# A change to a kernel

A Trainium2 kernel in raw Bass for eight cores. Each change is traced through the code before it is run; then its result is given, and at the end why.

## The inputs

From the reference program:

~~~python
kernel_name = 'mk_hybrid_d1_jaxref_r8_e373a1'
~~~

The reference program's inputs, by name, type and shape, before any split over the cores:

~~~text
L0_attn_a_x: float32 [2, 1024, 128]
L0_attn_a_W_q: float32 [128, 1024]
L0_attn_a_W_k: float32 [128, 1024]
L0_attn_a_W_v: float32 [128, 1024]
L0_attn_a_content_bias: float32 [16, 64]
L0_attn_a_relative_bias: float32 [16, 64]
L0_attn_a_W_rel: float32 [64, 64]
L0_attn_a_b_rel: float32 [64]
L0_attn_a_W_o: float32 [1024, 128]
L0_attn_a_b_o: float32 [128]
L0_attn_b_w_qkv: float32 [128, 384]
L0_attn_b_b_qkv: float32 [384]
L0_attn_b_w_out: float32 [128, 128]
L0_attn_b_b_out: float32 [128]
L0_ffn_W_r: float32 [128, 128]
L0_ffn_W_k: float32 [128, 128]
L0_ffn_W_v: float32 [128, 128]
L0_ffn_mu_r: float32 [128]
L0_ffn_mu_k: float32 [128]
~~~

## The kernel

This version passes the check below. Parts that the changes do not touch are left out, as marked.

~~~python
from contextlib import ExitStack
import numpy as np
import concourse.bass as bass
from concourse import mybir
P = 128
E = 128
NB, NT = 2, 1024
CORES = 8
QUARTERS = CORES // NB
OWN = NT // QUARTERS
NQ = OWN + 1
BLK = NT // P
H, D = 16, 64
NP_ = H // 2
CH = 512
CB = CH // P
NC = NT // CH
HALO = 16
SUB = 32
WIN = SUB + 2 * HALO
NW = CH // SUB
DELTAS = 2 * HALO + 1
RELW = DELTAS * H
HALVES = 2
HH = H // HALVES
HALFW = DELTAS * HH
CK = CH + 2 * HALO
KH = CK // 2
HB, DB = 16, 8
ROWG = 4
QUADS = HB // ROWG
ACT_ROWS = ROWG - 1
STEPS_B = QUADS * BLK
EPS = 1e-5
INF = 10000.0
SCALE = 1.0 / float(np.sqrt(np.float32(H * D)))
UNITS = [(0, 4), (4, 2), (6, 2)]
UNIT_SLOTS = [(0, 4), (3, 2), (0, 3)]
KEY_BLOCKS = [1, 2, 3, 4, 5, 0, 6, 7]
KEY_POS = [(0, 3), (3, 2), (5, 3)]
KEY_SLOTS = [(0, 3), (3, 2), (0, 3)]
SLOTS = 5
OWN_BLOCK = 1
FIRST_Q = OWN_BLOCK * P - 1
R_BANKS = ((2, 5, 0, 1), (6, 3, 4, 5))
R_LATE = {4: 3, 5: 0, 6: 5, 7: 3}
# ... lines 47 to 53 stand in the diff
EARLY_SLOTS = 7
LATE_SLOTS = 5
ALL_ACT = (7, 8)
FOURTH = {0: 3, 1: 2, 2: 3, 3: 2, 4: 3}
ALU = mybir.AluOpType
ACT = mybir.ActivationFunctionType
AX = mybir.AxisListType
F32 = mybir.dt.float32
BF16 = mybir.dt.bfloat16
FOLD = [("w_rel", P), ("enc", DELTAS), ("rb_t", H), ("brel", 1)]
BAND = [("wq", H * D), ("wk", H * D), ("cb_pair", NP_)]
VALUE = [("wv_t", NP_ * E), ("wo", NP_ * E)]
REST = [("bo", E), ("bout", E), ("wr_t", E), ("wk_t", E), ("wv2_t", E), ("mu", 2), ("wqkv", 3 * E), ("wq_swap", E),
        ("bkv", 2 * E), ("bq", 2), ("rot_cos", BLK * DB), ("rot_sin", BLK * DB), ("wout", NP_ * E),
        ("cos_q", NQ), ("sin_q", NQ), ("keep", BLK), ("has_prev", 1), ("in_quad", QUADS)]
def columns(fields):
    at, found = 0, {}
    for name, width in fields:
        found[name] = slice(at, at + width)
        at += width
    return found, at
def constants():
    inv = (1.0 / np.float32(10000.0) ** (np.arange(0, D, 2, dtype=np.float32) / np.float32(D))).astype(np.float32)
# ... lines 77 to 79 left out
def band_mask(turn):
# ... lines 81 to 84 left out
    return np.where(ok, 0.0, -INF / SCALE).reshape(BLK, P, WIN).transpose(1, 0, 2).astype(np.float32)
# ... lines 86 to 89 left out
def layouts(i):
# ... lines 91 to 94 left out
    rows = lambda t: t.reshape(BLK, P, DB).transpose(1, 0, 2).reshape(P, BLK * DB)
# ... lines 96 to 100 left out
    whole = {
        "w_rel": np.tile(a["L0_attn_a_W_rel"], (2, 2)), "enc": np.tile(const["enc"], (2, 1)),
        "rb_t": np.tile(a["L0_attn_a_relative_bias"].T, (2, 1)), "brel": np.tile(a["L0_attn_a_b_rel"][:, None], (2, 1)),
        "wq": a["L0_attn_a_W_q"], "wk": a["L0_attn_a_W_k"], "cb_pair": a["L0_attn_a_content_bias"].reshape(NP_, P).T,
# ... lines 105 to 114 left out
    shared = {"fold": pack(FOLD, whole), "band": pack(BAND, whole), "value": pack(VALUE, whole),
              "wq_t": pairs_t(a["L0_attn_a_W_q"]), "ident": const["ident"]}
    maps = []
    for core in range(CORES):
# ... lines 119 to 122 left out
        at = order[FIRST_Q:FIRST_Q + NQ]
        keys = order.reshape(BLK, P)[KEY_BLOCKS].reshape(NT)
        own = {
            "rot_cos": rows(cos[keys]), "rot_sin": rows(sin[keys]),
            "cos_q": np.tile(cos[at].T, (HB, 1)), "sin_q": np.tile(sin[at].T, (HB, 1)),
            "keep": np.broadcast_to((order[::P] != 0).astype(np.float32), (P, BLK)),
            "has_prev": np.full((P, 1), float(quarter > 0), np.float32),
        }
        x = a["L0_attn_a_x"][b][order].reshape(BLK, P, E).transpose(1, 0, 2)
        maps.append({**shared, "x": x, "mask": band_mask(turn), "rest": pack(REST, {**whole, **own})})
    return [{f"in_{k}": np.ascontiguousarray(v) for k, v in m.items()} for m in maps]
def need(eng, semaphore, n):
    if n > 0:
        eng.wait_ge(semaphore, n)
def program(nc, ins, out_dram, xn_dram, rel_dram, rotated_dram):
    ctx = ExitStack()
    with ctx:
        def sb(name, shape, dt=F32):
            return ctx.enter_context(nc.sbuf_tensor(name, shape, dt))
        def sem(name):
            return ctx.enter_context(nc.semaphore(name))
        def sems(text):
            return [sem(name) for name in text.split()]
        ps = ctx.enter_context(nc.psum_tensor("ps", [P, 8, 512], F32))
        x_tok = sb("x_tok", [P, BLK, E])
        ident = sb("ident", [P, P])
        mask = sb("mask", [P, BLK, WIN])
        band_at, band_w = columns(BAND)
        rest_at, rest_w = columns(REST)
        fold_at, fold_w = columns(FOLD)
# ... lines 153 to 155 left out
        wq, wk, cb_pair = (band[:, band_at[n]] for n in ("wq", "wk", "cb_pair"))
        R = {n: rest_in[:, s] for n, s in rest_at.items()}
# ... lines 158 to 160 left out
        eps, one = sb("eps", [P, 1]), sb("one", [P, 1])
        ones = sb("ones", [D, P])
        mu_rest = sb("mu_rest", [P, 2])
        mixed_w = sb("mixed_w", [P, 2, 2, E])
        stat = sb("stat", [P, BLK + 1, 6])
        mv = sb("mv", [P, BLK + 1, 2])
        lnv = sb("lnv", [P, BLK + 1])
        rstd = sb("rstd", [P, BLK + 1])
# ... lines 169 to 173 left out
        rm = sb("rm", [P, BLK, HALVES, WIN, HH])
# ... lines 175 to 181 left out
        arena = sb("arena", [P, 2 * 2 * BLK * NQ])
        zh = arena[:, 0:H * CH].rearrange("p (h t) -> p h t", h=H)
        fold = arena[:, 0:fold_w]
        value = arena[:, fold_w:fold_w + value_w]
        xn_at = fold_w + value_w
        xn = arena[:, xn_at:xn_at + BLK * E].rearrange("p (k e) -> p k e", e=E)
        wq_t = arena[:, xn_at + BLK * E:xn_at + BLK * E + NP_ * E].rearrange("p (g e) -> p g e", g=NP_)
# ... lines 189 to 194 left out
        rel_sb = fbuf[:, 0:BLK * RELW].rearrange("p (k a w) -> p k a w", k=BLK, a=HALVES)
        fx = sb("fx", [P, BLK, 1 + P])
        x3 = sb("x3", [P, NT])
        idle_early = x3[:, 0:CH // 2].bitcast(BF16)
# ... lines 199 to 204 left out
        cd_rel = kbuf[0:D, 2 * RELW:3 * RELW]
        relkey = kbuf[:, 3 * RELW:3 * RELW + 2 * DELTAS]
        late = sb("late", [P, 2 * SLOTS * E + 2 * BLK * E])
        k_turn = late[:, 0:2 * SLOTS * E].rearrange("p (a t) -> p a t", a=2)
        rk = late[:, 2 * SLOTS * E:2 * SLOTS * E + BLK * E].rearrange("p (k e) -> p k e", e=E)
        v_tok = late[:, 2 * SLOTS * E + BLK * E:].rearrange("p (k e) -> p k e", e=E)
# ... lines 211 to 214 left out
        LATE_POS = BLK - EARLY_POS
# ... lines 216 to 225 left out
        wf_late += [wf_of(wvo[:].rearrange("p h e -> p (h e)"), BLK)]
# ... lines 227 to 233 left out
        kt_flat = kt[:].rearrange("p a b t -> p (a b t)")
        z_sb = kt_flat[:, 0:2 * NQ].rearrange("p (s t) -> p s t", s=2)
        g_pad = kt_flat[:, 2 * NQ:2 * NQ + 2 * QSEL * P].rearrange("p (s t) -> p s t", s=2)
        g_sb = g_pad[:, :, P - 1:]
        xq = kt_flat[:, 2 * NQ + 2 * QSEL * P:2 * NQ + 2 * QSEL * P + QSEL * E].rearrange("p (k e) -> p k e", e=E)
        xh4, k4, e4, s4 = (fbuf[:, k * CH:k * CH + QSEL * E].rearrange("p (k e) -> p k e", e=E) for k in range(1, 5))
        fx4 = fbuf[:, 5 * CH:5 * CH + QSEL * E]
        out_sb = fbuf[:, 6 * CH:6 * CH + OWN].rearrange("p (k e) -> p k e", e=E)
        kt_bufs = [kt[:, b] for b in range(2)] + [late[:, b * 2 * CK:(b + 1) * 2 * CK].rearrange("p (a t) -> p a t", a=2) for b in range(2)]
        qt_bufs = [qt[:, b] for b in range(2)] + [late[:, 4 * CK:4 * CK + CH], fx[:].rearrange("p k t -> p (k t)")[:, BLK * (1 + P) - CH:]]
        x_loaded = [sem(f"x_loaded{half}") for half in range(2)]
        wq_t_loaded = [sem(f"wq_t_loaded{half}") for half in range(2)]
        ident_loaded, fold_loaded, band_loaded, mask_loaded, value_loaded, rest_loaded = sems(
            "ident_loaded fold_loaded band_loaded mask_loaded value_loaded rest_loaded")
# ... lines 248 to 254 stand in the diff
            "relkey_ps relkey_ev cd_ready g_ps g_ev c_ps c_ev r_ps r_ev")
        REL_PARTS = [(0, 0, 2), (0, 2, 4), (1, 0, 4)]
        rel_stored = [sem(f"rel_stored{g}") for g in range(len(REL_PARTS))]
        rm_in = [sem(f"rm_in{g}") for g in range(len(REL_PARTS))]
        rel_stored_late = sem("rel_stored_late")
        rm_in_late = [sem(f"rm_in_late{half}") for half in range(HALVES)]
        rm_dve, rm_pool = sems("rm_dve rm_pool")
        wvo_ps, wvo_ev = sems("wvo_ps wvo_ev")
        (q_ps, q_ev, k_ps, k_ev, s_ps, s_added, mx_done, sub_done, exp_done, sum_done, rec_done, norm_done, pt_ps, pt_ev,
         pv_ps, ze_ev, zo_ev, y_ps, x1_done) = sems(
            "q_ps q_ev k_ps k_ev s_ps s_added mx_done sub_done exp_done sum_done rec_done norm_done pt_ps pt_ev "
            "pv_ps ze_ev zo_ev y_ps x1_done")
        (f_st, f_mv, f_ln, f_rstd, f_xh, f_tps, f_tev, f_prevd, f_mixd, f_kps, f_rps, f_relu, f_sq, f_abs, f_exp, f_l1, f_ls, f_sig,
         f_vps, f_gate, f_out, f_back) = sems(
            "f_st f_mv f_ln f_rstd f_xh f_tps f_tev f_prevd f_mixd f_kps f_rps f_relu f_sq f_abs f_exp f_l1 f_ls f_sig f_vps f_gate f_out "
            "f_back")
        (b_st, b_mv, b_ln, b_rstd, b_xh, b_tps, b_tev, b_kps, b_vps, b_k, b_min, b_v, b_exp, b_elu, b_kt, b_t2, b_rot,
         key_kept) = sems(
            "b_st b_mv b_ln b_rstd b_xh b_tps b_tev b_kps b_vps b_k b_min b_v b_exp b_elu b_kt b_t2 b_rot key_kept")
        (xq_biased, qp_ps, qp_neg, qp_exp, qp_pos, qp_swap, qp_elu, qp_turn, qp_rot, mq_done, rot_stored, rot_in) = sems(
            "xq_biased qp_ps qp_neg qp_exp qp_pos qp_swap qp_elu qp_turn qp_rot mq_done rot_stored rot_in")
        (wf_first, wf_next, den_a, den_d, ln_done, r_act, r_dve, z_ps, z_ev, z_whole, g_done, g_last, o_ps) = sems(
            "wf_first wf_next den_a den_d ln_done r_act r_dve z_ps z_ev z_whole g_done g_last o_ps")
        out_stored = sem("out_stored")
        LAST = len(UNITS) + 1
        CLEARED = 6
        flat = lambda v: v.rearrange("p k e -> p (k e)")
        blocks = lambda v: v.rearrange("p (k e) -> p k e", e=E)
        def unit_rows(u):
            first, n = UNITS[u]
            slot, whole = UNIT_SLOTS[u]
            return first, n, slice(slot + whole - n, slot + whole), slice(first * P, (first + n) * P)
# ... lines 287 to 289 left out
        def unit_all(u):
            slot, n = UNIT_SLOTS[u]
            return n, slice(slot, slot + n)
        def key_rows(u):
            pos, n = KEY_POS[u]
            slot = KEY_SLOTS[u][0]
            return pos, n, slice(slot, slot + n)
# ... lines 297 to 329 left out
        SCHEDULE += [(quad, pos) for quad in range(QUADS) for pos in range(EARLY_POS if quad in EARLY_QUADS else 0, BLK)]
        PHASES = [(0, EARLY_POS), (EARLY_POS, 2 * EARLY_POS)]
        for quad in range(QUADS):
            first = PHASES[-1][1]
            PHASES.append((first, first + (LATE_POS if quad in EARLY_QUADS[:2] else BLK)))
# ... lines 335 to 351 left out
        def _(sp):
            half_x = lambda half: (x_tok[:, half * CB:(half + 1) * CB], ins["x"][:, half * CB:(half + 1) * CB])
            half_wq_t = lambda half: (wq_t[:, half * HH // 2:(half + 1) * HH // 2, :],
                                      ins["wq_t"].rearrange("p (g e) -> p g e", e=E)[:, half * HH // 2:(half + 1) * HH // 2, :])
            sp.dma_start(*half_x(0)).then_inc(x_loaded[0], 16)
            sp.dma_start(fold, ins["fold"]).then_inc(fold_loaded, 16)
            sp.dma_start(*half_wq_t(0)).then_inc(wq_t_loaded[0], 16)
            sp.dma_start(ident[:], ins["ident"]).then_inc(ident_loaded, 16)
            sp.dma_start(*half_x(1)).then_inc(x_loaded[1], 16)
            sp.dma_start(*half_wq_t(1)).then_inc(wq_t_loaded[1], 16)
            sp.dma_start(band[:], ins["band"]).then_inc(band_loaded, 16)
            sp.dma_start(mask[:], ins["mask"]).then_inc(mask_loaded, 16)
            def store_rel(g):
                half, lo, hi = REL_PARTS[g]
                sp.wait_ge(r_ev, half * CB + hi)
                dst = rel_dram[half, lo * P:hi * P, :].rearrange("(k p) w -> p k w", p=P)
                sp.dma_start(dst, rel_sb[:, lo:hi, half, :]).then_inc(rel_stored[g], 16)
            def load_windows(half, lo, hi, signal):
                for j in range(P // SUB):
                    src = bass.AP(tensor=rel_dram.tensor, offset=(half * NT + lo * P + j * SUB) * HALFW,
                                  ap=[[HALFW - HH, SUB], [P * HALFW, hi - lo], [1, WIN * HH]])
                    sp.dma_start(rm[j * SUB:(j + 1) * SUB, lo:hi, half].rearrange("p k w h -> p k (w h)"), src).then_inc(signal, 16)
            def load_rel(g):
                sp.wait_ge(rel_stored[g], 16)
                load_windows(*REL_PARTS[g], rm_in[g])
            store_rel(0)
            store_rel(1)
            load_rel(0)
            store_rel(2)
# ... lines 381 to 387 stand in the diff
            sp.dma_start(rest_in[:], ins["rest"]).then_inc(rest_loaded, 16)
            def load_tokens(c):
                src = bass.AP(tensor=xn_dram.tensor, offset=c * CH * E, ap=[[E, WIN], [SUB * E, NW], [1, E]])
                for par in range(2):
                    sp.dma_start(xwin[par * WIN:(par + 1) * WIN, c], src).then_inc(win_in[c], 16)
            sp.wait_ge(xn_stored, 16)
            sp.wait_ge(guard_stored, 32)
            load_tokens(0)
            for k in range(CB, BLK):
                sp.wait_ge(r_ev, HALVES * CB + k - CB + 1)
                sp.dma_start(rel_dram[:, k * P:(k + 1) * P, :].rearrange("a p w -> p a w"), rel_sb[:, k]).then_inc(rel_stored_late, 16)
            sp.wait_ge(rel_stored_late, 16 * CB)
            for half in range(HALVES):
                load_windows(half, CB, BLK, rm_in_late[half])
            load_tokens(1)
            sp.wait_ge(qp_rot, 1)
            for r in range(ROWG):
                by_quad = bass.AP(tensor=rotated_dram.tensor, offset=r * DB * NQ, ap=[[ROWG * DB * NQ, QUADS], [NQ, DB], [1, NQ]])
                sp.dma_start(by_quad, q_rot[r * P // ROWG:(r + 1) * P // ROWG, :]).then_inc(rot_stored, 16)
            sp.wait_ge(rot_stored, 16 * ROWG)
            sp.wait_ge(pv_ps, NC * NS)
            for pair in range(NP_):
                src = rotated_dram[pair * 2 * DB:(pair + 1) * 2 * DB, :].unsqueeze(1).broadcast_to([2 * DB, DB, NQ])
                sp.dma_start(rqx[:, pair, :], src).then_inc(rot_in, 16)
            sp.wait_ge(f_out, LAST)
            sp.dma_start(out_dram, out_sb).then_inc(out_stored, 16)
            sp.wait_ge(out_stored, 16)
        @block.gpsimd
        def _(pool):
            g = nc.gpsimd
            for view in (relkey, fx[:, 0, 0:1]):
                g.memset(view, 0.0).then_inc(cleared, 1)
            for view in (ones[:], one[:]):
                g.memset(view, 1.0).then_inc(cleared, 1)
            def prepare_weights():
                g.wait_ge(rest_loaded, 16)
                g.tensor_scalar(mu_rest[:], R["mu"], -1.0, 1.0, ALU.mult, ALU.add).then_inc(weights_ready, 1)
                g.wait_ge(weights_ready, 1)
                for k, w in enumerate((R["wr_t"], R["wk_t"])):
# ... lines 427 to 433 stand in the diff
                g.tensor_tensor(v, v, mask[:, k, :].unsqueeze(2).broadcast_to(list(v.shape)), ALU.add).then_inc(rm_pool, 1)
            def sub_max(n):
                v = sm[:, n % 2].rearrange("p k h w -> p (k h) w")
                g.wait_ge(mx_done, n + 1)
                g.tensor_tensor(v, v, mx[:, n % 2].unsqueeze(2).broadcast_to([P, CB * 2, WIN]), ALU.subtract).then_inc(sub_done, 1)
            def norm(n):
                v = pr[:, n % 2].rearrange("p k h w -> p (k h) w")
                g.wait_ge(rec_done, n + 1)
                g.tensor_tensor(v, v, rtot[:, n % 2].unsqueeze(2).broadcast_to([P, CB * 2, WIN]), ALU.mult).then_inc(norm_done, 1)
            def rotation(u):
                pos, n, at = key_rows(u)
                g.wait_ge(b_elu, u + 1)
                need(g, b_rot, u)
                src = kf[:, at].rearrange("p k (h d) -> p k h d", d=DB)
# ... lines 448 to 450 left out
                g.tensor_tensor(t1, src, table(rot_cos[:, pos:pos + n, :], DB), ALU.mult)
                for odd in range(2):
                    ins_ = g.tensor_tensor(t2[:, :, :, odd::2], src[:, :, :, 1 - odd::2],
                                           table(rot_sin[:, pos:pos + n, odd::2], DB // 2), ALU.mult)
                ins_.then_inc(b_t2, 1)
                g.wait_ge(b_t2, u + 1)
                g.tensor_tensor(rk[:, pos:pos + n].rearrange("p k (h d) -> p k h d", d=DB), t1, t2, ALU.add).then_inc(b_rot, 1)
            def features(dst, quad, pos, n, signal):
                for r in range(ROWG):
                    head = r * QUADS + quad
                    at = slice(head * DB, (head + 1) * DB)
                    ins_ = g.tensor_tensor(dst[:, r],
                                           rk[:, pos:pos + n, at].unsqueeze(3).broadcast_to([P, n, DB, DB]),
                                           v_tok[:, pos:pos + n, at].unsqueeze(2).broadcast_to([P, n, DB, DB]), ALU.mult)
                ins_.then_inc(signal, 1)
# ... lines 466 to 470 left out
            def bias_rows():
                g.wait_ge(f_out, 1)
                g.tensor_tensor(xq, x_tok[:, 0:QSEL, :], R["bout"].unsqueeze(1).broadcast_to([P, QSEL, E]), ALU.add).then_inc(xq_biased, 1)
            def turn_queries():
# ... lines 475 to 478 left out
                g.wait_ge(qp_exp, 2)
                g.tensor_tensor(q_elu[:, 1, :], q_elu[:, 1, :], q_neg[:, 1, :], ALU.add).then_inc(qp_turn, 1)
                g.wait_ge(qp_turn, 2)
                g.wait_ge(qp_elu, 1)
                g.tensor_tensor(q_rot, q_elu[:, 0, :], R["cos_q"], ALU.mult)
                g.tensor_tensor(q_turn, q_elu[:, 1, :], R["sin_q"], ALU.mult).then_inc(qp_turn, 1)
                g.wait_ge(qp_turn, 3)
                g.tensor_tensor(q_rot, q_rot, q_turn, ALU.add).then_inc(qp_rot, 1)
            def gather(pair):
                quad, slot = divmod(pair, 2)
                g.wait_ge(z_ev, 2 * (2 + quad) + slot + 1)
                if quad in EARLY_QUADS[:2]:
                    g.tensor_tensor(z_sb[:, slot, :], z_sb[:, slot, :], z_early[:, pair - 2, :], ALU.add).then_inc(z_whole, 1)
# ... lines 492 to 497 stand in the diff
            g.wait_ge(rm_in[1], 64)
            add_mask(3, 0)
            for c in range(NC):
                for p in range(NP_ + 1):
                    if p < NP_:
                        sub_max(c * NP_ + p)
                    if (c, p) == (0, 2):
                        g.wait_ge(rm_in[2], 64)
                        add_mask(1, 1)
                    if (c, p) == (0, 3):
                        add_mask(3, 1)
                    if p >= 1:
                        norm(c * NP_ + p - 1)
                if c == 0:
                    prepare_weights()
                    for half in range(HALVES):
                        g.wait_ge(rm_in_late[half], 64)
                        for k in range(CB, BLK):
                            add_mask(k, half)
                    g.wait_ge(rm_pool, CB + HALVES * CB)
# ... lines 518 to 528 left out
            g.memset(g_pad[:, :, 0:P - 1], 0.0).then_inc(cleared, 1)
# ... lines 530 to 542 left out
            late_features(2, EARLY_POS, LATE_POS)
            gather(2)
            gather(3)
            late_features(3, 0, BLK)
            gather(4)
            gather(5)
        @block.tensor
        def _(pe):
            t = nc.tensor
            def stay_warm(idle, n, bank):
                for _ in range(n):
                    t.matmul(ps[:, bank, :], idle[:, 0:P], idle, start=True, stop=True)
            t.wait_ge(idle_zeroed, 1)
            stay_warm(idle_early, WARM_START[0], 7)
# ... lines 557 to 567 stand in the diff
                    col = g * 2 * DELTAS
# ... lines 569 to 575 stand in the diff
            def relative_half(k, half, bank):
                return t.matmul(ps[:, bank, 0:HALFW], xT[:, HALO + k * P:HALO + (k + 1) * P],
                                g_rel[:, half * HALFW:(half + 1) * HALFW], start=True, stop=True)
# ... lines 579 to 602 stand in the diff
                t.matmul(ps[:, 0, :], wq[:, p * P:(p + 1) * P], xT[:, HALO + c * CH:HALO + (c + 1) * CH], start=True, stop=True).then_inc(q_ps, 1)
                need(t, k_ev, n)
                for k in range(2):
                    mm = t.matmul(ps[:, 1 + k, 0:KH], wk[:, p * P:(p + 1) * P], xT[:, c * CH + k * KH:c * CH + (k + 1) * KH],
                                  start=True, stop=True)
                mm.then_inc(k_ps, 1)
            def scores(c, p):
                n = c * NP_ + p
                t.wait_ge(q_ev, n + 1)
                t.wait_ge(k_ev, n + 1)
                need(t, s_added, n - 1)
                if (c, p) == (0, 2):
                    t.wait_ge(kt_cleared, 4)
                buf = p % AHEAD[c]
                for k in range(CB):
                    for j in range(P // SUB):
                        q0 = k * P + j * SUB
                        mm = t.matmul(ps[j * SUB:(j + 1) * SUB, 5 + p % 2, k * P:(k + 1) * P].rearrange("p (h w) -> p h w", h=2),
                                      qt_bufs[buf][:, q0:q0 + SUB], kt_bufs[buf][:, :, q0:q0 + WIN], start=True, stop=True)
                mm.then_inc(s_ps, 1)
            def turn_probs(c, p):
                n = c * NP_ + p
                t.wait_ge(norm_done, n + 1)
                need(t, pt_ev, n)
# ... lines 627 to 629 left out
            def value_weights(k):
                for g in range(HH // 2):
                    for par in range(2):
                        rows = slice(par * D, (par + 1) * D)
                        pair = k * HH // 2 + g
                        mm = t.matmul(ps[:, 3 + par, g * P:(g + 1) * P], wv_t[rows, pair, :], wo[rows, pair, :], start=True, stop=True)
                mm.then_inc(wvo_ps, 1)
            def weigh_values(c, v):
                n = c * NS + v
                evicted = n if (c, v) == (1, NS - 1) else n - 1
                need(t, ze_ev, evicted)
                need(t, zo_ev, evicted)
                k, part = divmod(v, 2) if c == 0 else STEPS[v]
                windows = range(part * WINS, (part + 1) * WINS) if c == 0 else range(P // SUB)
                pairs = slice(0, NP_) if c == 0 else slice(part * 4, part * 4 + 4)
                for w, at in enumerate(windows):
                    win = k * (P // SUB) + at
                    for par in range(2):
                        rows = slice(par * WIN, (par + 1) * WIN)
                        mm = t.matmul(step_bank(c, v, par)[:, w], xwin[rows, c, win, :],
                                      pt[rows, pairs, win * SUB:(win + 1) * SUB], start=True, stop=True)
# ... lines 651 to 659 left out
            def turn_in(u):
                first, n, at, _ = unit_rows(u)
                t.wait_ge(f_xh, u + 1)
                need(t, f_ls, u)
# ... lines 664 to 703 left out
            def turn_mid(u):
# ... lines 705 to 707 left out
                need(t, f_gate, u + 1 if u else 0)
# ... lines 709 to 737 left out
            def project_query(k):
                t.wait_ge(b_tev, 1)
                need(t, qp_neg, k)
                need(t, qp_pos, k)
                w = (R["wqkv"][:, 0:E], R["wq_swap"])[k]
                t.matmul(ps[:, QUERY_BANK, 0:NQ], w, x3[:, FIRST_Q:FIRST_Q + NQ], start=True, stop=True).then_inc(qp_ps, 1)
            def den(n):
# ... lines 745 to 747 left out
                need(t, ln_done, n)
# ... lines 749 to 752 left out
                for r in range(ROWG):
                    rows = slice(r * P // ROWG, (r + 1) * P // ROWG)
                    mm = t.matmul(ps[:, ACT_BANK + r if r < ACT_ROWS else bank, 0:NQ], kT[rows, pos * P:(pos + 1) * P], mq[rows, quad, :],
# ... lines 756 to 759 left out
            def z(n):
# ... lines 761 to 770 left out
                for pair in range(2):
                    if n == first:
                        need(t, z_ev, 2 * phase - 1 + pair)
                    for h in range(2):
                        r = 2 * pair + h
                        mm = t.matmul(ps[h * D:(h + 1) * D, Z_BANKS[pair], 0:NQ], feature_weights(n, r), recips(n)[:, r, :],
# ... lines 777 to 783 left out
            def output(pair):
                t.wait_ge(cleared, CLEARED + 1)
# ... lines 786 to 797 left out
            t.wait_ge(band_loaded, 16)
            t.wait_ge(r_ev, CB)
            t.wait_ge(xt_ev, 2)
            t.wait_ge(xt_halo, 2)
            for p in range(AHEAD[0]):
                proj(0, p)
            t.wait_ge(r_ev, HALVES * CB)
            for c in range(NC):
                for p in range(NP_):
                    scores(c, p)
                    if c == 0 and p in (3, 4):
                        t.wait_ge(value_loaded, 16)
                        need(t, wvo_ev, 2 * (p - 3))
                        value_weights(p - 3)
                    if p + AHEAD[c] < NP_:
                        proj(c, p + AHEAD[c])
# ... lines 814 to 829 left out
                if c == 0:
                    t.wait_ge(s_added, NP_)
                    relative(CB + 2)
                    t.wait_ge(r_ev, HALVES * CB + 1)
                    relative(CB + 3)
                    turn_probs(c, NP_ - 2)
                    t.wait_ge(r_ev, HALVES * CB + 2)
# ... lines 837 to 839 left out
                    t.wait_ge(r_ev, HALVES * CB + CB)
                if c == 0:
# ... lines 842 to 844 left out
                    t.wait_ge(q_ev, NP_ + 2)
# ... lines 846 to 932 left out
            stay_warm(idle_late, WARM_END[0] + WARM_END[1], 5)
# ... lines 934 to 937 left out
            stay_warm(idle_late, WARM_END[2], 5)
            t.wait_ge(f_tev, LAST + 1)
            t.wait_ge(weights_ready, 2)
            for k in range(OWN // P):
                for back in range(2):
                    at = (k + 1) * P - back
                    mm = t.matmul(ps[:, 0, k * P:(k + 1) * P], fx4[:, at:at + P], mixed_w[:, 0, back, :], start=(back == 0), stop=(back == 1))
            mm.then_inc(f_rps, 1)
            for back in range(2):
                mm = t.matmul(ps[:, 2, 0:OWN], mixed_w[:, 1, back, :], fx4[:, P - back:P - back + OWN], start=(back == 0), stop=(back == 1))
            mm.then_inc(f_kps, 1)
            stay_warm(idle_late, WARM_END[3], 5)
            t.wait_ge(f_sq, LAST)
            for k in range(OWN // P):
                mm = t.matmul(ps[:, 4, k * P:(k + 1) * P], k4[:, k, :], R["wv2_t"], start=True, stop=True)
            mm.then_inc(f_vps, 1)
        @block.scalar
# ... lines 955 to 968 stand in the diff
                a.activation(lnv[:, at], mv[:, at, 1], ACT.Ln, bias=eps[:, 0:1]).then_inc(lnv0, 1)
                a.wait_ge(lnv0, half + 1)
                a.activation(rstd[:, at], lnv[:, at], ACT.Exp, scale=-0.5).then_inc(rstd0, 1)
            def keep_folded(half):
                a.wait_ge(g_ps, half + 1)
                a.copy(g_rel.rearrange("p (a d h) -> p a d h", a=HALVES, h=HH)[:, half],
                       ps[:, 3 + half, 0:HALFW].rearrange("p (h d) -> p d h", d=DELTAS)).then_inc(g_ev, 1)
            def turned_rows(half):
                a.wait_ge(xt_ps, half + 1)
                a.copy(xT[:, HALO + half * CH:HALO + (half + 1) * CH], ps[:, 6 + half, :]).then_inc(xt_ev, 1)
                if half == 0:
                    a.copy(xT[:, HALO + NT:], ps[:, 6, 0:HALO]).then_inc(xt_halo, 1)
# ... lines 981 to 997 stand in the diff
                    ins_ = a.copy(kt_bufs[buf][rows, par, :].rearrange("p (a t) -> p a t", a=2), ps[rows, 1:3, 0:KH])
                ins_.then_inc(k_ev, 1)
            def exp_s(c, p):
                n = c * NP_ + p
                a.wait_ge(sub_done, n + 1)
                need(a, pt_ps, n - 1)
                a.activation(pr[:, p % 2], sm[:, p % 2], ACT.Exp, scale=SCALE).then_inc(exp_done, 1)
            def evac_probs(c, p):
                a.wait_ge(pt_ps, c * NP_ + p + 1)
                a.copy(pt[:, p, :], ps[:, 7, :]).then_inc(pt_ev, 1)
            def evac_value_weights(k):
                a.wait_ge(wvo_ps, k + 1)
                for par in range(2):
                    a.copy(wvo[:, HH * k + par:HH * (k + 1):2, :], ps[:, 3 + par, :].rearrange("p (h e) -> p h e", e=E)).then_inc(wvo_ev, 1)
            def evac_even(c, v):
                a.wait_ge(pv_ps, c * NS + v + 1)
                need(a, y_ps, 2 * c)
                a.copy(step_view(c, v, 0), step_bank(c, v, 0)).then_inc(ze_ev, 1)
            def rstd_of(at, u, mv_s, ln_s, rstd_s):
                a.wait_ge(mv_s, u + 1)
                a.activation(lnv[:, at], mv[:, at, 1], ACT.Ln, bias=eps[:, 0:1]).then_inc(ln_s, 1)
                a.wait_ge(ln_s, u + 1)
                a.activation(rstd[:, at], lnv[:, at], ACT.Exp, scale=-0.5).then_inc(rstd_s, 1)
            def rstd_in(u):
                first, n = UNITS[u]
                rstd_of(slice(first, first + n), u, f_mv, f_ln, f_rstd)
            def rstd_mid(u):
                first = UNITS[u][0]
                rstd_of(slice(first, first + UNIT_SLOTS[u][1]), u, b_mv, b_ln, b_rstd)
# ... lines 1027 to 1041 left out
            def log_one_plus(u):
# ... lines 1043 to 1047 left out
                a.activation(ee, ee, ACT.Ln, bias=one[:, 0:1]).then_inc(f_l1, 1)
# ... lines 1049 to 1069 left out
            a.wait_ge(band_loaded, 16)
            for p in range(AHEAD[0]):
                evac_proj(0, p)
            for c in range(NC):
                if c == 1:
                    rstd_in(0)
                for p in range(NP_ + 1):
# ... lines 1077 to 1082 left out
                    if p + AHEAD[c] < NP_:
                        evac_proj(c, p + AHEAD[c])
# ... lines 1085 to 1116 left out
            def copy_sums(phase):
                for slot in range(2):
# ... lines 1119 to 1121 left out
                    else:
                        need(a, g_done, 2 * (phase - 3) + slot + 1)
# ... lines 1124 to 1133 left out
            a.activation(q_elu[:, 1, :], ps[:, QUERY_BANK, 0:NQ], ACT.Identity, bias=R["bq"][:, 1:2]).then_inc(qp_swap, 1)
# ... lines 1135 to 1189 left out
            a.activation(lnv[:, 0:QSEL], mv[:, 0:QSEL, 1], ACT.Ln, bias=eps[:, 0:1]).then_inc(f_ln, 1)
            a.wait_ge(f_ln, LAST)
            a.activation(rstd[:, 0:QSEL], lnv[:, 0:QSEL], ACT.Exp, scale=-0.5).then_inc(f_rstd, 1)
# ... lines 1193 to 1201 left out
            a.activation(ee, ee, ACT.Ln, bias=one[:, 0:1]).then_inc(f_l1, 1)
            a.wait_ge(f_ls, LAST)
            a.activation(ee, ee, ACT.Exp).then_inc(f_sig, 1)
        @block.vector
        def _(dve):
            d = nc.vector
            d.memset(idle_early, 0.0).then_inc(idle_zeroed, 1)
            d.memset(eps[:], EPS)
            d.memset(kt[D:P, :, 0, :], 0.0).then_inc(cleared, 1)
            d.memset(kt[0:D, :, 1, :], 0.0).then_inc(cleared, 1)
            def stats_first(half):
                at = range(half * CB, (half + 1) * CB)
                d.wait_ge(x_loaded[half], 16)
                for k in at:
                    ins_ = d.bn_stats(stat[:, k, :], x_tok[:, k, :])
                ins_.then_inc(st0, 1)
                d.wait_ge(st0, half + 1)
# ... lines 1219 to 1229 stand in the diff
                                ALU.add).then_inc(r_ev, 1)
            def evac_relative(k):
                bank = R_LATE[k]
                d.wait_ge(r_ps, HALVES * CB + k - CB + 1)
                d.tensor_tensor(rel_sb[:, k], ps[:, bank:bank + 2, 0:HALFW], c_rel.rearrange("p (a w) -> p a w", a=HALVES),
                                ALU.add).then_inc(r_ev, 1)
            def add_mask(k, half):
# ... lines 1237 to 1242 stand in the diff
            d.tensor_tensor(cd_rel.rearrange("p (a d h) -> p a d h", a=HALVES, h=HH),
# ... lines 1244 to 1262 stand in the diff
            d.wait_ge(rm_in[1], 64)
            add_mask(2, 0)
            def add_relative(c, p):
                n = c * NP_ + p
                d.wait_ge(s_ps, n + 1)
                need(d, exp_done, n - 1)
                if c == 0 and p % (NP_ // 2) == 0:
                    half = p // (NP_ // 2)
                    d.wait_ge(rm_dve, 2 * (half + 1))
                    d.wait_ge(rm_pool, 2 * (half + 1))
                if c == 1 and p % (NP_ // 2) == 0:
                    d.wait_ge(rm_pool, CB + CB * (p // (NP_ // 2) + 1))
                d.tensor_tensor(sm[:, p % 2], ps[:, 5 + p % 2, :].rearrange("p (k h w) -> p k h w", h=2, w=WIN),
                                rm[:, c * CB:(c + 1) * CB, 2 * p // HH, :, 2 * p % HH:2 * p % HH + 2].rearrange("p k w h -> p k h w"),
                                ALU.add).then_inc(s_added, 1)
                d.wait_ge(s_added, n + 1)
                d.tensor_reduce(mx[:, p % 2, :], sm[:, p % 2].rearrange("p k h w -> p (k h) w"), AX.X, ALU.max).then_inc(mx_done, 1)
            def total(c, p):
                n = c * NP_ + p
                d.wait_ge(exp_done, n + 1)
                d.tensor_reduce(tot[:, p % 2, :], pr[:, p % 2].rearrange("p k h w -> p (k h) w"), AX.X, ALU.add).then_inc(sum_done, 1)
                d.wait_ge(sum_done, n + 1)
                need(d, norm_done, n - 1)
                d.reciprocal(rtot[:, p % 2, :], tot[:, p % 2, :]).then_inc(rec_done, 1)
            def evac_odd(c, v):
                d.wait_ge(pv_ps, c * NS + v + 1)
                need(d, y_ps, 2 * c)
                d.tensor_copy(step_view(c, v, 1), step_bank(c, v, 1)).then_inc(zo_ev, 1)
            X1_OF = [(0, 2), (2, 3), (3, 4)]
            def first_sum(u):
# ... lines 1293 to 1298 left out
                for k, half in enumerate(range(*X1_OF[u])):
                    d.wait_ge(y_ps, half + 1)
                    d.tensor_tensor(x1[:, at.start + 2 * k:at.start + 2 * k + 2], blocks(ps[:, Y_BANKS[half // 2][half % 2], 0:2 * P]),
                                    x_tok[:, 2 * half:2 * half + 2, :], ALU.add).then_inc(x1_done, 1)
                d.wait_ge(x1_done, X1_OF[u][1])
                stats(u, first, n, lambda k: x1[:, at.start + k, :], f_st, f_mv)
            def stats(u, col, n, src, st_s, mv_s):
                for k in range(n):
                    ins_ = d.bn_stats(stat[:, col + k, :], src(k))
                ins_.then_inc(st_s, 1)
                d.wait_ge(st_s, u + 1)
                for k in range(n):
                    ins_ = d.bn_aggr(mv[:, col + k, :], stat[:, col + k, :])
                ins_.then_inc(mv_s, 1)
            def normalise(u, col, n, slot, src, mv_s, rstd_s, xh_s):
                d.wait_ge(mv_s, u + 1)
                d.wait_ge(rstd_s, u + 1)
                for k in range(n):
                    ins_ = d.tensor_scalar(xh[:, slot + k, :], src(k), mv[:, col + k, 0:1], rstd[:, col + k:col + k + 1],
                                           ALU.subtract, ALU.mult)
                ins_.then_inc(xh_s, 1)
# ... lines 1320 to 1322 left out
            def previous(u):
# ... lines 1324 to 1326 left out
                ins_ = d.tensor_tensor(fx[:, lo:first + n, 0], fx[:, lo - 1:first + n - 1, P], R["keep"][:, lo:first + n], ALU.mult)
                if u == 2:
                    ins_ = d.tensor_copy(fx[:, 0, 0:1], fx[:, BLK - 1, P:])
                ins_.then_inc(f_back, 1)
            def mix(u):
# ... lines 1332 to 1336 left out
                need(d, f_kps, u)
                for k in range(2):
                    d.tensor_scalar(blocks(f_prev[:, k, 0:n * P]), back, mu_rest[:, k:k + 1], None, ALU.mult).then_inc(f_prevd, 1)
                for k in range(2):
                    d.wait_ge(f_prevd, 2 * u + k + 1)
                    d.scalar_tensor_tensor(blocks(f_mix[:, k, 0:n * P]), now, R["mu"][:, k:k + 1], blocks(f_prev[:, k, 0:n * P]),
                                           ALU.mult, ALU.add).then_inc(f_mixd, 1)
            def log_sigmoid(u):
# ... lines 1345 to 1347 left out
                d.scalar_tensor_tensor(ee, gate_bank(u, 0, n), 0.0, ee, ALU.min, ALU.subtract).then_inc(f_ls, 1)
            def ffn_out(u):
                n, at = unit_all(u)
                return x1[:, at] if u == 2 else x_tok[:, UNITS[u][0]:UNITS[u][0] + n, :]
            def gate(u):
# ... lines 1353 to 1355 left out
                d.tensor_tensor(f_e[:, at], blocks(key_bank(u, 0, n)), f_e[:, at], ALU.mult).then_inc(f_gate, 1)
                d.wait_ge(f_gate, u + 1)
                d.tensor_tensor(ffn_out(u), f_e[:, at], x1[:, at], ALU.add).then_inc(f_out, 1)
            def square_relu(dst, keys, n):
# ... lines 1360 to 1362 left out
                d.tensor_tensor(dst, dst, dst, ALU.mult).then_inc(f_sq, 1)
# ... lines 1364 to 1371 left out
            def add_bias(u):
# ... lines 1373 to 1376 left out
                need(d, b_t2, min(u, 1))
                d.tensor_tensor(kf[:, at], blocks(k_bank(u, 0, n)), wide_bias(0, n), ALU.add).then_inc(b_k, 1)
                d.wait_ge(b_k, u + 1)
                d.tensor_scalar(kneg[:, at], kf[:, at], 0.0, None, ALU.min).then_inc(b_min, 1)
            def value_bias(u):
                pos, n, _ = key_rows(u)
                d.wait_ge(b_vps, u + 1)
                d.tensor_tensor(v_tok[:, pos:pos + n, :], blocks(v_bank(u, 0, n)), wide_bias(1, n), ALU.add).then_inc(b_v, 1)
            def elu_one(u):
                at = key_rows(u)[2]
                d.wait_ge(b_exp, u + 1)
                d.scalar_tensor_tensor(kf[:, at], kf[:, at], 0.0, kneg[:, at], ALU.max, ALU.add).then_inc(b_elu, 1)
            def split_query():
                for dst, bound, signal in ((q_neg, ALU.min, qp_neg), (q_elu, ALU.max, qp_pos)):
                    d.wait_ge(qp_ps, 1)
                    d.tensor_scalar(dst[:, 0, :], ps[:, QUERY_BANK, 0:NQ], R["bq"][:, 0:1], 0.0, ALU.add, bound).then_inc(signal, 1)
            def mask_queries():
                d.wait_ge(qp_pos, 1)
                d.wait_ge(qp_exp, 1)
                d.tensor_tensor(q_elu[:, 0, :], q_elu[:, 0, :], q_neg[:, 0, :], ALU.add).then_inc(qp_elu, 1)
                d.wait_ge(qp_elu, 1)
                for quad in QUERY_TURN:
                    d.tensor_scalar(mq[:, quad, :], q_elu[:, 0, :], R["in_quad"][:, quad:quad + 1], None, ALU.mult).then_inc(mq_done, 1)
# ... lines 1400 to 1402 left out
            for c in range(NC):
# ... lines 1404 to 1433 left out
                if c == 0:
                    for k in range(CB + 2, BLK):
# ... lines 1436 to 1480 left out
            for pair in range(NP_ - 2, NP_):
# ... lines 1482 to 1485 left out
                d.tensor_tensor(g_sb[:, slot, :], ps[:, Z_BANKS[slot], 0:NQ], rqx[:, pair, :], ALU.mult).then_inc(g_last, 1)
            d.wait_ge(o_ps, NP_)
            for k in range(QSEL):
                ins_ = d.bn_stats(stat[:, k, :], x4[:, k, :])
            ins_.then_inc(f_st, 1)
            d.wait_ge(f_st, LAST)
            for k in range(QSEL):
                ins_ = d.bn_aggr(mv[:, k, :], stat[:, k, :])
            ins_.then_inc(f_mv, 1)
            d.wait_ge(f_mv, LAST)
            d.wait_ge(f_rstd, LAST)
            for k in range(QSEL):
                ins_ = d.tensor_scalar(xh4[:, k, :], x4[:, k, :], mv[:, k, 0:1], rstd[:, k:k + 1], ALU.subtract, ALU.mult)
            ins_.then_inc(f_xh, 1)
            own = slice(0, OWN // P)
            square_relu(flat(k4[:, own]), ps[:, 2, 0:OWN], LAST)
            d.wait_ge(f_l1, LAST)
            d.scalar_tensor_tensor(flat(e4[:, own]), ps[:, 0, 0:OWN], 0.0, flat(e4[:, own]), ALU.min, ALU.subtract).then_inc(f_ls, 1)
            d.wait_ge(f_sig, LAST)
            d.wait_ge(f_vps, LAST)
            d.tensor_tensor(s4[:, own], blocks(ps[:, 4, 0:OWN]), e4[:, own], ALU.mult).then_inc(f_gate, 1)
            d.wait_ge(f_gate, LAST)
            d.tensor_tensor(out_sb, s4[:, own], x4[:, 1:], ALU.add).then_inc(f_out, 1)
def kernel(**inputs):
# ... lines 1510 to 1515 left out
    xn = nc.dram_tensor("normalised", [NT + 2 * HALO, E], F32, kind="Internal").ap()
    rel = nc.dram_tensor("relative", [HALVES, NT, HALFW], F32, kind="Internal").ap()
    rotated = nc.dram_tensor("rotated", [P, NQ], F32, kind="Internal").ap()
    program(nc, ins, out, xn, rel, rotated)
# ... lines 1520 to 1522 left out
~~~

## The check

Each version is built for the chip and then run in the instruction-level simulator with its race detector on. The run must end, and the outputs must be finite and agree with the reference within bounds. A version can fail by a data race, a semaphore race, a deadlock, NaN or inf, wrong values, a read of memory that it has not written, or a refusal by the build. The simulator fills memory that was never written with NaN and refuses most reads of bytes that still belong to an earlier tile.

## Change 1, to the kernel above

~~~diff
--- before.py
+++ after.py
@@ -47,7 +47,7 @@
 AHEAD = (4, 2)
 STEP_BANKS = ((5, 0), (0, 5))
 Y_BANKS = ((4, 7), (4, 2))
-WARM_START = (5, 3, 2)
+WARM_START = (7, 3)
 WARM_END = (2, 14, 3, 3)
 QSEL = 3
 EARLY_QUADS = (1, 2, 0)
@@ -248,7 +248,8 @@
         kt_cleared = sem("kt_cleared")
         cleared, weights_ready, residual_ready = sems("cleared weights_ready residual_ready")
         idle_zeroed = sem("idle_zeroed")
-        st0, mv0, lnv0, rstd0, xn0, xt_ps, xt_ev, xt_halo = sems("st0 mv0 lnv0 rstd0 xn0 xt_ps xt_ev xt_halo")
+        st0, mv0, lnv0, rstd0, xt_ps, xt_ev, xt_halo = sems("st0 mv0 lnv0 rstd0 xt_ps xt_ev xt_halo")
+        xn0 = [sem(f"xn0_{half}") for half in range(2)]
         guard_stored, xn_stored = sems("guard_stored xn_stored")
         win_in = [sem(f"win_in{c}") for c in range(NC)]
         relkey_ps, relkey_ev, cd_ready, g_ps, g_ev, c_ps, c_ev, r_ps, r_ev = sems(
@@ -381,7 +382,8 @@
             load_rel(1)
             load_rel(2)
             sp.dma_start(value, ins["value"]).then_inc(value_loaded, 16)
-            sp.wait_ge(xn0, 2)
+            sp.wait_ge(xn0[0], 1)
+            sp.wait_ge(xn0[1], 1)
             sp.dma_start(xn_dram[0:HALO, :], xn[P - HALO:P, BLK - 1, :]).then_inc(guard_stored, 16)
             sp.dma_start(xn_dram[HALO + NT:, :], xn[0:HALO, 0, :]).then_inc(guard_stored, 16)
             sp.dma_start(xn_dram[HALO:HALO + NT, :].rearrange("(k p) e -> p k e", p=P), xn).then_inc(xn_stored, 16)
@@ -427,7 +429,8 @@
                     g.tensor_scalar(mixed_w[:, k, 0, :], w, R["mu"][:, k:k + 1], None, ALU.mult)
                     ins_ = g.tensor_scalar(mixed_w[:, k, 1, :], w, mu_rest[:, k:k + 1], None, ALU.mult)
                 ins_.then_inc(weights_ready, 1)
-                g.wait_ge(xn0, 2)
+                g.wait_ge(xn0[0], 1)
+                g.wait_ge(xn0[1], 1)
                 g.tensor_tensor(x_tok[:], x_tok[:], R["bo"].unsqueeze(1).broadcast_to([P, BLK, E]), ALU.add).then_inc(residual_ready, 1)
             def add_mask(k, half):
                 v = rm[:, k, half]
@@ -492,6 +495,16 @@
                     g.wait_ge(z_whole, pair - 1)
                 need(g, o_ps, pair - 1)
                 g.tensor_tensor(g_sb[:, slot, :], z_sb[:, slot, :], rqx[:, pair, :], ALU.mult).then_inc(g_done, 1)
+            g.wait_ge(rstd0, 2)
+            g.wait_ge(mv0, 2)
+            for k in range(CB, BLK):
+                ins_ = g.tensor_scalar(xn[:, k, :], x_tok[:, k, :], mv[:, k, 0:1], rstd[:, k:k + 1], ALU.subtract, ALU.mult)
+            ins_.then_inc(xn0[1], 1)
+            g.wait_ge(xn0[1], 1)
+            for b in range(2, 4):
+                g.memset(kt_bufs[b][D:P, 0, :], 0.0).then_inc(kt_cleared, 1)
+                g.memset(kt_bufs[b][0:D, 1, :], 0.0).then_inc(kt_cleared, 1)
+            g.wait_ge(kt_cleared, 4)
             g.wait_ge(mask_loaded, 16)
             g.wait_ge(rm_in[0], 64)
             add_mask(1, 0)
@@ -557,11 +570,12 @@
             t.wait_ge(fold_loaded, 16)
             t.matmul(ps[:, 2, 0:DELTAS], fold[0:D, fold_at["w_rel"]], fold[0:D, fold_at["enc"]], start=True, stop=True).then_inc(relkey_ps, 1)
             stay_warm(idle_early, WARM_START[1], 7)
-            t.wait_ge(cleared, CLEARED)
-            t.wait_ge(cd_ready, 1)
-            for half in range(HALVES):
-                mm = t.matmul(ps[:, half, 0:HALFW], ones[:], cd_rel[:, half * HALFW:(half + 1) * HALFW], start=True, stop=True)
-            mm.then_inc(c_ps, 1)
+            def constant_rows():
+                t.wait_ge(cleared, CLEARED)
+                t.wait_ge(cd_ready, 1)
+                for half in range(HALVES):
+                    mm = t.matmul(ps[:, half, 0:HALFW], ones[:], cd_rel[:, half * HALFW:(half + 1) * HALFW], start=True, stop=True)
+                mm.then_inc(c_ps, 1)
             def folded_keys(half):
                 t.wait_ge(wq_t_loaded[half], 16)
                 for g in range(HH // 2):
@@ -569,7 +583,7 @@
                     mm = t.matmul(ps[:, 3 + half, col:col + 2 * DELTAS], wq_t[:, half * HH // 2 + g, :], relkey, start=True, stop=True)
                 mm.then_inc(g_ps, 1)
             def turn_rows(half):
-                t.wait_ge(xn0, half + 1)
+                t.wait_ge(xn0[half], 1)
                 for k in range(CB):
                     mm = t.transpose(ps[:, 6 + half, k * P:(k + 1) * P], xn[:, half * CB + k, :], ident[:])
                 mm.then_inc(xt_ps, 1)
@@ -579,24 +593,24 @@
             def relative(k):
                 relative_half(k, 0, R_LATE[k])
                 relative_half(k, 1, R_LATE[k] + 1).then_inc(r_ps, 1)
+            t.wait_ge(ident_loaded, 16)
+            turn_rows(0)
             t.wait_ge(relkey_ev, 1)
             folded_keys(0)
-            t.wait_ge(ident_loaded, 16)
-            turn_rows(0)
+            constant_rows()
             folded_keys(1)
-            stay_warm(idle_early, WARM_START[2], 7)
+            t.wait_ge(xt_ev, 1)
             t.wait_ge(g_ev, 1)
-            t.wait_ge(xt_ev, 1)
             for k in range(CB):
                 if k == 2:
                     t.wait_ge(c_ev, 1)
                 relative_half(k, 0, R_BANKS[0][k]).then_inc(r_ps, 1)
+            turn_rows(1)
             t.wait_ge(g_ev, 2)
             for k in range(CB):
                 if k == CB - 1:
                     t.wait_ge(r_ev, 2)
                 relative_half(k, 1, R_BANKS[1][k]).then_inc(r_ps, 1)
-            turn_rows(1)
             def proj(c, p):
                 n = c * NP_ + p
                 need(t, q_ev, n)
@@ -955,14 +969,15 @@
         def _(act):
             a = nc.scalar
             a.preload_act_table_set("natural_log_exp_and_others")
-            a.wait_ge(fold_loaded, 16)
-            a.wait_ge(relkey_ps, 1)
-            a.wait_ge(cleared, CLEARED)
-            for h in range(2):
-                rows = slice(h * D, (h + 1) * D)
-                ins_ = a.activation(relkey[rows, h * DELTAS:(h + 1) * DELTAS], ps[rows, 2, 0:DELTAS], ACT.Identity,
-                                    bias=fold[rows, fold_at["brel"]])
-            ins_.then_inc(relkey_ev, 1)
+            def keep_relkey():
+                a.wait_ge(fold_loaded, 16)
+                a.wait_ge(cleared, CLEARED)
+                a.wait_ge(relkey_ps, 1)
+                for h in range(2):
+                    rows = slice(h * D, (h + 1) * D)
+                    ins_ = a.activation(relkey[rows, h * DELTAS:(h + 1) * DELTAS], ps[rows, 2, 0:DELTAS], ACT.Identity,
+                                        bias=fold[rows, fold_at["brel"]])
+                ins_.then_inc(relkey_ev, 1)
             def rstd_first(half):
                 at = slice(half * CB, (half + 1) * CB)
                 a.wait_ge(mv0, half + 1)
@@ -981,17 +996,19 @@
                 else:
                     a.copy(xT[:, 0:HALO], ps[:, 7, CH - HALO:]).then_inc(xt_halo, 1)
             rstd_first(0)
+            keep_relkey()
+            turned_rows(0)
             keep_folded(0)
-            turned_rows(0)
+            rstd_first(1)
             keep_folded(1)
-            rstd_first(1)
             turned_rows(1)
             def evac_proj(c, p):
                 n = c * NP_ + p
-                a.wait_ge(q_ps, n + 1)
-                need(a, s_ps, p - AHEAD[0] + 1 if c == 0 else n - 1 if p >= 2 else AHEAD[0] + p + 1)
                 buf = p % AHEAD[c]
-                a.activation(qt_bufs[buf], ps[:, 0, :], ACT.Identity, bias=cb_pair[:, p:p + 1]).then_inc(q_ev, 1)
+                if n >= AHEAD[0]:
+                    a.wait_ge(q_ps, n + 1)
+                    need(a, s_ps, p - AHEAD[0] + 1 if c == 0 else n - 1 if p >= 2 else AHEAD[0] + p + 1)
+                    a.activation(qt_bufs[buf], ps[:, 0, :], ACT.Identity, bias=cb_pair[:, p:p + 1]).then_inc(q_ev, 1)
                 a.wait_ge(k_ps, n + 1)
                 for par in range(2):
                     rows = slice(D * par, D * par + D)
@@ -1219,11 +1236,11 @@
                 for k in at:
                     ins_ = d.bn_aggr(mv[:, k, :], stat[:, k, :])
                 ins_.then_inc(mv0, 1)
-            def normalise_first(half):
-                d.wait_ge(rstd0, half + 1)
-                for k in range(half * CB, (half + 1) * CB):
+            def normalise_first():
+                d.wait_ge(rstd0, 1)
+                for k in range(CB):
                     ins_ = d.tensor_scalar(xn[:, k, :], x_tok[:, k, :], mv[:, k, 0:1], rstd[:, k:k + 1], ALU.subtract, ALU.mult)
-                ins_.then_inc(xn0, 1)
+                ins_.then_inc(xn0[0], 1)
             def evac_relative_half(k, half):
                 d.wait_ge(r_ps, half * CB + k + 1)
                 d.tensor_tensor(rel_sb[:, k, half], ps[:, R_BANKS[half][k], 0:HALFW], c_rel[:, half * HALFW:(half + 1) * HALFW],
@@ -1237,6 +1254,7 @@
                 v = rm[:, k, half]
                 d.tensor_tensor(v, v, mask[:, k, :].unsqueeze(2).broadcast_to(list(v.shape)), ALU.add).then_inc(rm_dve, 1)
             stats_first(0)
+            normalise_first()
             d.wait_ge(fold_loaded, 16)
             d.wait_ge(relkey_ev, 1)
             shape = [D, HALVES, DELTAS, HH]
@@ -1244,19 +1262,19 @@
                             relkey[0:D, 0:DELTAS].unsqueeze(1).unsqueeze(3).broadcast_to(shape),
                             fold[0:D, fold_at["rb_t"]].rearrange("p (a h) -> p a h", a=HALVES).unsqueeze(2).broadcast_to(shape),
                             ALU.mult).then_inc(cd_ready, 1)
-            normalise_first(0)
+            stats_first(1)
             d.wait_ge(c_ps, 1)
             d.tensor_copy(c_rel.rearrange("p (a w) -> p a w", a=HALVES), ps[:, 0:2, 0:HALFW]).then_inc(c_ev, 1)
-            stats_first(1)
             d.wait_ge(c_ev, 1)
-            for k in range(CB):
-                evac_relative_half(k, 0)
-            normalise_first(1)
-            for k in range(CB):
-                evac_relative_half(k, 1)
-            for b in range(2, 4):
-                d.memset(kt_bufs[b][D:P, 0, :], 0.0).then_inc(kt_cleared, 1)
-                d.memset(kt_bufs[b][0:D, 1, :], 0.0).then_inc(kt_cleared, 1)
+            for half in range(HALVES):
+                for k in range(CB):
+                    evac_relative_half(k, half)
+            def evac_query(p):
+                d.wait_ge(q_ps, p + 1)
+                d.tensor_scalar(qt_bufs[p], ps[:, 0, :], cb_pair[:, p:p + 1], None, ALU.add).then_inc(q_ev, 1)
+            d.wait_ge(band_loaded, 16)
+            for p in range(AHEAD[0]):
+                evac_query(p)
             d.wait_ge(mask_loaded, 16)
             d.wait_ge(rm_in[0], 64)
             add_mask(0, 0)
~~~

### Trace

1. Hunks in order.
 - `WARM_START` becomes `(7, 3)`.
 - `xn0` becomes two semaphores. SP, Pool (`prepare_weights`) and PE waits are rewritten for them.
 - Pool gains the normalisation of blocks 4..7 of `xn` and the four `kt_bufs[2..3]` memsets on `kt_cleared`.
 - PE: `constant_rows` becomes a function. `turn_rows(0)` goes before `folded_keys(0)`, and `turn_rows(1)` goes between the two `relative_half` loops. The third warm block goes.
 - ACT: `keep_relkey` follows `rstd_first(0)`, `turned_rows(0)` precedes `keep_folded(0)`, and `rstd_first(1)` precedes `keep_folded(1)`. `evac_proj` skips the query copy for n < 4.
 - DVE: normalises only half 0, moves `stats_first(1)` earlier, drops the memsets, and gains `evac_query` for p = 0..3.

2. Names. The printed index 2 of `WARM_START` is removed, and indices 0 and 1 remain. Every printed wait on `xn0` is now indexed. Each of the two semaphores gets exactly one increment: `xn0[0]` from DVE, `xn0[1]` from Pool. Would one shared semaphore have been ambiguous with two producers? Not here: Pool increments only after its wait for `mv0` 2, which DVE raises after its own increment; with the split each `wait_ge(..., 1)` has one possible source. One more semaphore makes about 134 in total, against the 256 on the core, of which some are reserved.

3. Pool normalisation. It reads `x_tok[:, 4..7]`, `mv[:, 4..7]` and `rstd[:, 4..7]`.
 - `rstd0` reaches 2 only from ACT's second `rstd_first`, which waits `mv0` 2.
 - `mv0` 2 comes from DVE's `stats_first(1)`, which waits `x_loaded[1]` 16. The loaded bytes are thus ordered before Pool.
 - Pool also waits `mv0` 2 itself.
 - All operands are SBUF fp32 and the two pointer scalars share a dtype. Pool already runs `tensor_scalar` with a pointer scalar from `mu_rest`.
 - The four instructions write disjoint blocks and the last one increments. Pool then waits `xn0[1]`, so Q7 core skew is closed for the full instruction.
 - Blocks 0..2 of that loop carry no increment, so their visibility relies on Pool order. Each core takes its share in order, and completion of the last instruction needs every core to have finished it, hence also the earlier ones.

4. Readers of `xn`. SP waits both semaphores before its three DMAs. PE `turn_rows(half)` waits `xn0[half]`. Pool's in-place `x_tok` addition waits both: `xn0[0]` orders DVE's read of blocks 0..3, and `mv0` 2 orders the bn_stats reads. No reader is left uncovered.

5. The memsets. `kt_bufs[2]` is `late[0:2*CK]` and `kt_bufs[3]` is `late[2*CK:4*CK]`. Pool zeroes rows 64..127 of par 0 and rows 0..63 of par 1. ACT writes rows 0..63 of par 0 and rows 64..127 of par 1, which is disjoint. `qt_bufs[2]` begins at `4*CK`, which is also disjoint. PE reads the zeros at `(0, 2)` after `kt_cleared` 4, and all four increments are Pool's. Closed.

6. PSUM banks on PE, early part.
 - Warm matmuls use bank 7 and relkey uses bank 2. `turn_rows(0)` writes bank 6, `folded_keys(0)` bank 3, `constant_rows` banks 0 and 1, and `folded_keys(1)` bank 4.
 - Relative half 0 writes banks 2, 5, 0, 1. Bank 2 was read by ACT before `relkey_ev` 1, which PE has waited. Banks 0 and 1 were read by DVE before `c_ev` 1, waited at k = 2.
 - `turn_rows(1)` writes bank 7, touched before only by PE.
 - Relative half 1 writes 6, 3, 4, 5. Bank 3 was freed by `g_ev` 1, bank 4 by `g_ev` 2, and bank 5 by `r_ev` 2 at k = 3.

7. Bank 6 has a second reader. `turned_rows(0)` increments `xt_ev` and then copies `ps[:, 6, 0:HALO]` on `xt_halo`. PE has waited only `xt_ev` 1 by then. Can PE overwrite bank 6 during the halo copy? PE waits `g_ev` 2 before relative half 1. That increment is the copy of `keep_folded(1)`, two functions after the halo copy on ACT. The PSUM page calls ScalarE's queue strict FIFO. Also, `rstd_first(1)` sits between them with self waits. The read has finished.

8. Liveness. Chain by engine:
 - DVE `stats_first(0)` gives `mv0` 1, and ACT `rstd_first(0)` gives `rstd0` 1. DVE `normalise_first` gives `xn0[0]`, and PE `turn_rows(0)` gives `xt_ps` 1.
 - ACT `keep_relkey` needs `cleared` 6 (four from Pool, two from DVE, all before any new wait) and `relkey_ps` 1, issued before PE reaches `xn0[0]`. It gives `relkey_ev`.
 - DVE writes `cd_rel`, then runs `stats_first(1)`, then waits `c_ps`. PE `folded_keys(0)` needs `relkey_ev`, and `constant_rows` needs `cd_ready`. Both come.
 - ACT: `xt_ev` 1, `g_ev` 1, `rstd0` 2, `g_ev` 2. Pool: `xn0[1]`. PE: half 0, then `turn_rows(1)`, then half 1. ACT `turned_rows(1)` gives `xt_ev` 2.
 - Pool waits for rm only after `xn0[1]`, so SP's `store_rel(2)` on `r_ev` 8 is reachable. No cycle.

9. `eps` is now read by `rstd_first(0)` without an earlier `cleared` wait. Unordered? ACT waits `mv0` 1; DVE issues `d.memset(eps[:], EPS)` before the bn_aggr that increments it, with a `st0` self wait between. Ordered. DVE's own read of `mv` in `normalise_first` follows `rstd0` 1, which implies `mv0` 1.

10. `evac_query`. PE `proj(0, p)` writes bank 0 and increments `q_ps`, and DVE waits p + 1. `proj(0, p+1)` does `need(t, q_ev, n)` before rewriting bank 0. `cb_pair` is covered by `band_loaded` 16. Operands are one PSUM tensor and one SBUF pointer, and the output is SBUF. ACT reads banks 1 and 2 meanwhile, which are other banks. Before `proj(0, 0)`, PE waits `r_ev` 4 and `xt_ev` and `xt_halo` 2, so banks 0..2 are free.

11. Does PE stall against DVE, which drains all eight relative rows first? PE issues all eight before `proj`, so DVE passes and reaches `q_ps` 1. `add_mask(0, 0)` comes after all four queries. No cycle.

12. `q_ev` now has two producers: 1..4 from DVE, later ones from ACT. Can ACT's fifth increment meet a wait meant for DVE? ACT waits `q_ps` 5, and `proj` with n = 4 waits `q_ev` 4. All DVE increments precede it. ACT's overwrite of `qt_bufs[0]` waits `s_ps` 1, after `scores(0,0)` waited `q_ev` 1. For p = 0..3 the dropped `need(a, s_ps, p - 3)` was never positive, so the key copy loses nothing. For n ≥ 4 it stays.

13. `qt_bufs[3]` is the tail of `fx`, starting at column 520. Pool's `fx[:, 0, 0:1]` is column 0. Later users of `late` and `fx` follow the scores; some of their lines are left out, but their order hangs on scores, which now wait the same counts.

14. Weighing. No fault found. The riskiest new accesses are Pool's read of `x_tok`, `mv` and `rstd`, closed by `g.wait_ge(rstd0, 2)`, and the shared `q_ev`, closed by `need(t, q_ev, n)` in `proj`. The forecast is a pass.

Verdict before the run: it passes the check (chance of passing: 88 in 100).

### Result

The version passed the check.

## Why change 1 passed

A near version failed with a data race:

~~~text
RaceCondition: Serialization hazard (Pool instruction with Q7 core 4 writing SBUF partitions 64-79 then Pool instruction with Q7 core 0 writing SBUF partitions 64-79): the earlier instruction is Pool instruction #13 and engine Pool is only synchronized with Pool instructions through #8 when the current instruction issues; two Q7 cores both reading, or both writing, the same 16 SBUF partitions at the same time can corrupt data and hang the Pool engine (seen on trn2 hardware). Make the Pool engine wait for the earlier instruction's completion before it issues the current one.
Earlier instruction:
[cut]
~~~

From that version to this one:

~~~diff
--- before.py
+++ after.py
@@ -501,7 +501,9 @@
                 ins_ = g.tensor_scalar(xn[:, k, :], x_tok[:, k, :], mv[:, k, 0:1], rstd[:, k:k + 1], ALU.subtract, ALU.mult)
             ins_.then_inc(xn0[1], 1)
+            g.wait_ge(xn0[1], 1)
             for b in range(2, 4):
                 g.memset(kt_bufs[b][D:P, 0, :], 0.0).then_inc(kt_cleared, 1)
                 g.memset(kt_bufs[b][0:D, 1, :], 0.0).then_inc(kt_cleared, 1)
+            g.wait_ge(kt_cleared, 4)
             g.wait_ge(mask_loaded, 16)
             g.wait_ge(rm_in[0], 64)
~~~

Moving the half-1 normalisation and the `kt_bufs` memsets to Pool creates a change of start partition between neighbouring Pool instructions. `xn[:, k, :]` starts at partition 0, so Q7 core 4 writes partitions 64-79. `kt_bufs[b][D:P, 0, :]` starts at 64, so Q7 core 0 writes 64-79. Pool program order does not hold one core behind another (GPSIMD page). The rule that two cores must not write the same 16 partitions at once, even at different bytes, comes from the message.

The near version lacked both added waits, and its message names core 4 and then core 0 on 64-79. The start-0 instruction #13 is likely the last `g.tensor_scalar(xn[:, k, :], ...)`, and the later one the first `D:P` memset. Here `g.wait_ge(xn0[1], 1)` separates them.

By the same map, `g.wait_ge(kt_cleared, 4)` covers the way back: core 0's `D:P` memset write, then core 4's share of `add_mask(1, 0)`. No run shows that second wait removed alone (not run).

The neighbouring memsets need no wait: `D:P` and `0:D` halves are disjoint, and equal halves use the same map. The data dependencies hold through `g.wait_ge(rstd0, 2)`, `g.wait_ge(mv0, 2)` and the split `xn0`.

On a chip. No chip run of this version is shown, and a pass in the simulator leaves that open.

The trace in hindsight. The forecast was right, but the deciding place was only half seen. Step 3 noted that `xn0[1]` closes core skew, yet step 5 closed the memsets on disjoint bytes, without the start-64 core map or Pool's own `g.wait_ge(kt_cleared, 4)`. Step 14 named other accesses as riskiest.

False details: step 2, "about 134": the printed names give 135. Step 3, "Blocks 0..2 of that loop": the instructions without increment are blocks 4, 5 and 6. Step 7, "two functions after the halo copy": `keep_folded(1)` is the third function after `turned_rows(0)`, behind `keep_folded(0)` and `rstd_first(1)`; its conclusion stands.

Step 13 rested on left-out lines for later users of `late` and `fx`; the pass settles that doubt for the simulator only.

To carry over. When work moves to Pool, map each operand's partitions to Q7 cores from its start partition, and look for a Pool wait on the earlier instruction wherever neighbours with different starts have different cores write the same 16 partitions, even at disjoint bytes.
